# A change to a kernel

A Trainium2 kernel in raw Bass. Each change is traced through the code before it is run; then its result is given, and at the end why.

## The inputs

From the reference program:

~~~python
kernel_name = 'mk_adj_preln_d4_adj_r2_af1c97'
~~~

The reference program's inputs, by name, type and shape:

~~~text
x: float32 [1354, 256]
adj: float32 [1354, 1354]
L0_gnn_weight: float32 [256, 256]
L0_gnn_learnable_diag_1: float32 [256]
L0_gnn_bias: float32 [256]
L1_gnn_W_sa: float32 [256, 256]
L1_gnn_a_sa: float32 [1, 512]
L1_gnn_W_gcnb: float32 [256, 256]
L1_gnn_b_gcnb: float32 [256]
L1_gnn_Wa: float32 [1, 512]
L1_gnn_ba: float32 [1]
L1_gnn_Wb: float32 [1, 512]
L1_gnn_bb: float32 [1]
L2_gnn_W_stack: float32 [2, 256, 512]
L3_gnn_W1: float32 [256, 64]
L3_gnn_W2: float32 [64, 64]
L3_gnn_W3: float32 [256, 64]
L3_gnn_U1: float32 [2, 256, 256]
L3_gnn_U2: float32 [2, 256, 256]
L3_gnn_U3: float32 [2, 256, 256]
L3_gnn_gamma: float32 [256]
L3_gnn_beta: float32 [256]
~~~

## The kernel

This version passes the check below. Parts that the changes do not touch are left out, as marked.

~~~python
from contextlib import ExitStack
import concourse.bass as bass
from concourse import mybir
F32 = mybir.dt.float32
F32R = mybir.dt.float32r
U32 = mybir.dt.uint32
ALU = mybir.AluOpType
ACT = mybir.ActivationFunctionType
AX = mybir.AxisListType
P = 128
N = 1354
NT = -(-N // P)
NP = NT * P
D = 256
KB = D // P
BANK = 512
# ... lines 17 to 21 left out
PIECES = [(0, 4), (4, 8), (8, NT)]
BASE_BITS = 0x38000000
TOP_BIT = 26
SEARCH_BITS = 27
# ... lines 26 to 40 stand in the diff
        return
    eng.wait_ge(sem, value)
def pipeline(eng, *steps, peel=3, first=0, ring=2):
    def turn(t, place, static):
        for lag, step in steps:
# ... lines 46 to 57 left out
def later(step, first):
    def rest(t, place):
        if not isinstance(t, int) or t >= first:
            step(t, place)
    return rest
def each_tile(eng, step):
    with eng.Fori(0, NT, 1) as t:
        step(t)
def build(nc, x, adjT, w0, d0, b0, w_sa, a_sa, w_gc, b_gc, wa, ba, wb, bb, w_l2, w1, w2, w3, u1, u2, u3, gamma,
          beta, out):
    with ExitStack() as ctx:
        def sb(name, shape, dt=F32, at=ctx):
            return at.enter_context(nc.sbuf_tensor(name, shape, dt))
        def sem(name):
            return ctx.enter_context(nc.semaphore(name))
        X = sb("x_rows", [P, NT, D])
# ... lines 74 to 88 stand in the diff
        ident = sb("ident", [P, P])
        onezero = sb("onezero", [P, NT, 2])
        ticks = sb("ticks", [P, 40])
        bcast = sb("bcast", [P, D])
        stats = sb("stats", [P, NT, 6])
        mv = sb("mean_var", [P, NT, 2])
        var = sb("var_eps", [P, NT])
# ... lines 96 to 99 left out
        nmax, zsum, rz, rowsum, rrow, colsum, rcol = (small[:, k, :] for k in range(7))
        cut, mass, bits, cand, keep, zkept, rkept, target = (small[:, 7 + k, :] for k in range(8))
        den, rden, ra = (small[:, 15 + k, :] for k in range(3))
        nudged, relu_sum, sign_sum, upper, below, above, strict, ties, qlim, short, over, acc, open_, tied, bad = (
# ... lines 104 to 107 left out
        flags = sb("flags", [P, 3])
        real = sb("real_row", [P, 1])
        flag_i = sb("flag_int", [1, 3], U32)
# ... lines 111 to 117 left out
        raw = TMP[:, 0:KB * 520].rearrange("p (k n) -> p k n", k=KB)
# ... lines 119 to 121 left out
        with ExitStack() as scope:
            AT = sb("adj_t", [P, NT, NP], F32, scope)
# ... lines 124 to 132 left out
            with ExitStack() as s2:
                TH = sb("whs_t_hi", [P, 4, NP], F32R, s2)
                TL = sb("whs_t_lo", [P, 4, NP], F32R, s2)
# ... lines 136 to 147 stand in the diff
                TQH = sb("qk_t_hi", [P, 2, NP], F32R, s4)
                TQL = sb("qk_t_lo", [P, 2, NP], F32R, s4)
            with ExitStack() as s5:
# ... lines 151 to 156 left out
            VQH = sb("wqk_hi", [P, KB, D], F32R, scope)
# ... lines 158 to 163 left out
        SC = ctx.enter_context(nc.psum_tensor("scores", [P, 3 * BANK], F32))
        TP = ctx.enter_context(nc.psum_tensor("turned_ps", [P, 3 * BANK], F32))
        OUT = [ctx.enter_context(nc.psum_tensor(f"out{b}", [P, BANK], F32)) for b in range(2)]
        pbank = [[SC[:, 0:BANK], SC[:, BANK:2 * BANK], SC[:, 2 * BANK:]],
# ... lines 168 to 171 left out
        ld_adj, ld_small, ld_l1, ld_w, ld_late, stored = (sem(n) for n in (
            "ld_adj", "ld_small", "ld_l1", "ld_w", "ld_late", "stored"))
        consts = sem("consts")
        raw_ready = sem("raw_ready")
        w_hi, w_lo = sem("w_hi"), sem("w_lo")
        w12_t, w12_c, w12_m, w12_d = (sem(n) for n in ("w12_t", "w12_c", "w12_m", "w12_d"))
        var_ready, std_ready, norm_ready = sem("var_ready"), sem("std_ready"), sem("norm_ready")
        h_rows = sem("h_made")
        staged = sem("rows_staged")
        turned = sem("rows_turned")
        turn_hi, turn_lo = sem("turn_hi"), sem("turn_lo")
        projected = sem("projected")
        proj_hi, proj_read = sem("proj_hi"), sem("proj_read")
        strip_hi, strip_lo = sem("strip_hi"), sem("strip_lo")
        gathered, gather_read = sem("gathered"), sem("gather_read")
        q_staged, scored, maxed, exped = (sem(n) for n in ("q_staged", "scored", "maxed", "exped"))
        strip_turned, masked, kept = sem("strip_turned"), sem("masked"), sem("kept")
# ... lines 189 to 195 stand in the diff
        tie_step = {name: sem(f"tie_step_{name}") for name in KEEP}
        second_look = {name: sem(f"second_look_{name}") for name in KEEP}
        pads = sem("pads")
        col_sums = sem("col_sums")
        dve_done = sem("dve_done")
        fin, x_beta = sem("final_rows"), sem("x_plus_beta")
        dve_mid, dve_tail, dve_seq = (sem(n) for n in ("dve_mid", "dve_tail", "dve_seq"))
        fin_a = sem("final_scaled")
        block = ctx.enter_context(nc.Block())
        def w_rows(w):
            return w.rearrange("(k p) n -> p k n", p=P)
# ... lines 207 to 214 left out
                return t * P, P
            return None, 0
        def turned_products(t, r, banks):
# ... lines 218 to 223 stand in the diff
        def _(sp):
            for k, (t0, t1) in enumerate(PIECES):
                sp.dma_start(X[:, t0:t1, :],
                             x[t0 * P:t1 * P, :].rearrange("(t p) d -> p t d", p=P)).then_inc(ld_x[k], 16)
            sp.dma_start(d1[:, :], d0.rearrange("(k p) -> p k", p=P), allow_slow_non_contiguous=True).then_inc(ld_small, 16)
            sp.dma_start(bcast[:, :], b0.rearrange("(a n) -> a n", a=1).broadcast_to([P, D])).then_inc(ld_small, 16)
            sp.dma_start(raw[:, :, 0:D], w_rows(w0)).then_inc(ld_w, 16)
# ... lines 231 to 243 left out
            sp.wait_ge(turned, PJ["L1"] + NT)
            sp.dma_start(raw[:, :, 0:64], w_rows(w1)).then_inc(ld_w, 16)
            sp.dma_start(raw[0:64, 0, 64:128], w2).then_inc(ld_w, 16)
            sp.wait_ge(w12_m, 1)
            sp.dma_start(raw[:, :, 0:2 * D], w_rows(w_l2[0])).then_inc(ld_w, 16)
            sp.wait_ge(strip_lo, STR["L2a"] + NT)
            sp.wait_ge(strip_hi, STR["L2a"] + NT)
# ... lines 251 to 269 stand in the diff
                sp.dma_start(out[t0 * P:full * P, :].rearrange("(t p) d -> p t d", p=P),
                             Y[:, t0:full, :]).then_inc(stored, 16)
            sp.dma_start(out[full * P:N, :], Y[0:N - full * P, full, :]).then_inc(stored, 16)
# ... lines 273 to 280 stand in the diff
        def _(pool):
            pool.memset(ident[:, :], 0.0).then_inc(consts, 1)
            pool.memset(onezero[:, :, :], 0.0).then_inc(consts, 1)
# ... lines 284 to 286 left out
            pool.memset(onezero[:, :, 0:1], 1.0).then_inc(consts, 1)
            pool.memset(same_tile[:, :, 1:9], 1.0).then_inc(consts, 1)
            pool.memset(same_tile[:, :, 0:1], 0.0).then_inc(consts, 1)
            pool.affine_select(out=real[:, :], in_=onezero[:, 0, 1:2], compare_op=ALU.is_ge, fill=1.0,
                               base=-(N - (NT - 1) * P), pattern=[[0, 1]], channel_multiplier=1).then_inc(consts, 1)
            def lo_of_tmp(name, src):
                def step(t, b):
                    wait(pool, strip_hi, STR[name] + t + 1)
                    wait(pool, gathered, GA[name] + t - 1)
                    pool.tensor_tensor(SL[:, b, :, :], jrows(src[b]), SH[:, b, :, :].bitcast(F32),
                                       ALU.subtract).then_inc(strip_lo, 1)
                return step
            def stage_q(s0, kb, src_hi, src_lo, dst_hi, dst_lo):
                def step(t, b):
                    wait(pool, scored, s0 + t - 1)
                    pool.tensor_copy(dst_hi(b), src_hi[:, 0:kb, cols(t)])
                    pool.tensor_copy(dst_lo(b), src_lo[:, 0:kb, cols(t)]).then_inc(q_staged, 1)
# ... lines 304 to 306 left out
            def q_a(s0):
                return stage_q(s0, 1, TQH, TQL, lambda b: AQH[:, b:b + 1, :], lambda b: AQL[:, b:b + 1, :])
            for name in ("L2a", "L2b"):
# ... lines 310 to 319 stand in the diff
                pipeline(pool, (0, q_a(SCO[name])))
                if name == "A0":
                    pool.wait_ge(ld_late, 32)
# ... lines 323 to 325 left out
        def _(act):
            def split_w(name, dst, src):
                act.wait_ge(raw_ready, WPREP[name])
                act.activation(dst, src, ACT.Copy).then_inc(w_hi, 1)
# ... lines 330 to 333 left out
            def stage_norm(p0):
                def step(t, r):
                    wait(act, turned, p0 + t - 3)
                    act.activation(rows_in[:, r:r + 1, :], X[:, bass.ds(t, 1), :], ACT.Relu,
                                   bias=nmr[:, bass.ds(t, 1)], scale=rstd[:, bass.ds(t, 1)]).then_inc(staged, 1)
                return step
            def stage_copy(p0, src):
                def step(t, r):
                    wait(act, turned, p0 + t - 3)
                    act.activation(rows_in[:, r:r + 1, :], src[:, bass.ds(t, 1), :], ACT.Copy).then_inc(staged, 1)
                return step
            def turn(p0):
                def step(t, r):
                    wait(act, turned, p0 + t + 1)
                    wait(act, projected, p0 + t - 2 - r % 2)
                    act.activation(hT_H[:, :, r, :], turned_bank(r % 2), ACT.Copy).then_inc(turn_hi, 1)
                return step
            def evac(p0, *parts):
                def step(t, r):
                    wait(act, projected, p0 + t + 1)
                    ins = None
                    for part in parts:
                        done = part(t, r)
                        ins = ins if done is None else done
                    ins.then_inc(proj_hi, 1)
                return step
            def project_rows(p0, stage, *parts, peel=7, before=()):
                pipeline(act, (2, turn(p0)), (0, stage), *before, (4, evac(p0, *parts)), peel=peel, ring=RT)
            def turned_part(dst, banks):
                def part(t, r):
                    for c, n, src, which in turned_products(t, r, banks):
                        ins = act.activation(dst(c, n)[:, which, :], src, ACT.Copy)
                    return ins if turned_products(t, r, banks) else None
                return part
            def copy_part(dst, bank, c0, n, scale=None):
                def part(t, r):
                    b = r % 2
                    if scale is None:
                        return act.activation(dst(t), pbank[b][bank][:, c0:c0 + n], ACT.Copy)
# ... lines 373 to 383 stand in the diff
                    wait(act, gathered, GA[name] + t - 1)
                    act.activation(SH[:, b, :, :], jrows(src[b]), ACT.Copy).then_inc(strip_hi, 1)
                return step
            def exp_l2(s0):
                def step(t, b):
                    wait(act, maxed, s0 + t + 1)
                    wait(act, strip_turned, s0 + t - 1)
                    act.activation(expt[b][:, 0:N], SC[:, 0:N], ACT.Exp, bias=nmax[:, bass.ds(t, 1)],
                                   accum_out=zsum[:, bass.ds(t, 1)]).then_inc(exped, 1)
# ... lines 393 to 396 left out
            root("L0")
            act.wait_ge(w_lo, WPREP["L0"])
            project_rows(PJ["L0"], stage_norm(PJ["L0"]), copy_part(lambda t: F1[:, bass.ds(t, 1), 0:D], 0, D, D))
# ... lines 400 to 406 stand in the diff
            project_rows(
                PJ["L1"], stage_norm(PJ["L1"]), copy_part(lambda t: F1[:, bass.ds(t, 1), 0:D + 2], 0, 0, D + 2),
                copy_part(lambda t: SLB[:, cols(t)], 2, 0, P))
            act.wait_ge(projected, PJ["L1"] + NT)
            act.wait_ge(proj_read, PJ["L1"] + NT)
# ... lines 412 to 438 left out
            def norm_h(t, r=0):
                act.activation(H[:, bass.ds(t, 1), :], X[:, bass.ds(t, 1), :], ACT.Relu, bias=nmr[:, bass.ds(t, 1)],
                               scale=rstd[:, bass.ds(t, 1)]).then_inc(h_rows, 1)
            for name in ("L2a", "L2b"):
# ... lines 443 to 445 left out
                act.wait_ge(w_lo, WPREP[name])
                act.wait_ge(gathered, GA[name])
                project_rows(
                    PJ[name], stage_norm(PJ[name]) if name == "L2a" else stage_copy(PJ[name], H), copy_part(lambda t: FH[:, bass.ds(t, 1), 0:D], 0, 0, D),
                    turned_part(lambda c, n: TH[:, :, bass.ds(c, n)], 2),
                    before=[(1, norm_h)] if name == "L2a" else [])
                act.wait_ge(pads, 1)
# ... lines 453 to 480 stand in the diff
                    act.activation(E[:, bass.ds(t, 1), :], [SC, TP][b][:, 0:N], ACT.Exp, bias=nmax[:, bass.ds(t, 1)],
                                   accum_out=zsum[:, bass.ds(t, 1)]).then_inc(exped, 1)
                return step
            def coarse(name):
                out2 = UA[:, :, :].rearrange("p t d -> p (t d)")
                before = COARSE_BITS["A0"] if name == "A1" else 0
                with act.Fori(0, COARSE_BITS[name], 1) as i:
                    act.wait_ge(cand_ready, i + (before + 1))
                    for k in range(2 * ACT_TILES):
                        t = DVE_TILES + k // 2
                        if k >= 2:
                            act.wait_ge(act_step, i * (2 * ACT_TILES) + (before * 2 * ACT_TILES + k - 1))
                        act.activation(out2[:, (k % 2) * N:(k % 2 + 1) * N], E[:, t, :],
                                       [ACT.Relu, ACT.Sign][k % 2], bias=nudged[:, t:t + 1],
                                       accum_out=[relu_sum, sign_sum][k % 2][:, t:t + 1]).then_inc(act_step, 1)
            def strip_of_turned(name):
                def step(t, b):
                    wait(act, strip_turned, SCO[name] + t + 1)
# ... lines 499 to 506 stand in the diff
            act.wait_ge(gather_read, GA["A0"] + NT)
            act.wait_ge(w_lo, WPREP["L3a"])
            project_rows(
                PJ["L3a"], stage_copy(PJ["L3a"], UA), copy_part(lambda t: H[:, bass.ds(t, 1), :], 0, D, D),
# ... lines 511 to 516 stand in the diff
            act.activation(std[:, :], var[:, :], ACT.Sqrt).then_inc(std_ready, 1)
            act.wait_ge(norm_ready, NORM["end"])
            def last(t):
                act.activation(Y[:, bass.ds(t, 1), :], Y[:, bass.ds(t, 1), :], ACT.Identity,
                               bias=nmr[:, bass.ds(t, 1)], scale=rstd[:, bass.ds(t, 1)]).then_inc(fin_a, 1)
            each_tile(act, last)
        @block.tensor
        def _(pe):
# ... lines 525 to 535 left out
            def rows_times(r, dst, wh, wl, c0, n):
                terms = [(hT_H, wh), (hT_L, wh), (hT_H, wl)]
                for m, (left, right) in enumerate(terms):
                    for k in range(KB):
                        ins = pe.matmul(dst, left[:, k, r, :], right[:, k, c0:c0 + n], start=(m == 0 and k == 0),
                                        stop=(m == 2 and k == KB - 1))
                return ins
# ... lines 543 to 549 left out
            def turned_blocks(t, r, wh, wl, blocks):
                ins = None
                for k in range(blocks):
                    _, n = turned_width(t, r)
                    if n:
                        bank = pbank[r // 2][1 + k // 2]
# ... lines 556 to 558 left out
                def step(t, r):
                    wait(pe, turn_lo, p0 + t + 1)
                    wait(pe, turn_hi, p0 + t + 1)
                    wait(pe, proj_read, p0 + t - 1)
                    wait(pe, proj_hi, p0 + t - 1)
                    body(t, r).then_inc(projected, 1)
                return step
            def project_rows(p0, body, peel=7):
                pipeline(pe, (1, turn(p0)), (3, project(p0, body)), peel=peel, ring=RT)
            def gather(name, *groups):
# ... lines 569 to 579 left out
            def gather_adj(bank, features, t, n):
                for j in range(NT):
                    ins = pe.matmul(bank[:, 0:n], AT[:, j, cols(t)], features[:, j, 0:n], start=(j == 0),
                                    stop=(j == NT - 1))
                ins.then_inc(gathered, 1)
            def gather_l0(t, b):
                wait(pe, gather_read, GA["L0"] + t - 1)
                gather_adj(OUT[b], F1, t, D)
# ... lines 588 to 594 stand in the diff
                    pe.wait_ge(gather_read, GAL1A[t - 1])
                for j in range(NT):
                    ins = pe.matmul(OUT[1][:, 0:D + 1], jrows(l1_strip[t % 3])[:, j, :], F2[:, j, 0:D + 1],
                                    start=(j == 0), stop=(j == NT - 1))
                ins.then_inc(gathered, 1)
            def gather_whole(name):
                def step(t, b):
                    wait(pe, strip_hi, STR[name] + t + 1)
                    wait(pe, gather_read, GA[name] + t - 1)
                    for j in range(NT):
                        ins = pe.matmul(OUT[b][:, 0:D], KT[:, b, j, :], H[:, j, :], start=(j == 0), stop=(j == NT - 1))
                    ins.then_inc(gathered, 1)
# ... lines 607 to 619 left out
                def step(t, b):
                    wait(pe, exped, s0 + t + 1)
                    wait(pe, masked, m0 + t)
                    for j in range(NT):
                        ins = pe.transpose(TP[:, j * P:(j + 1) * P], expt[b][:, j * P:(j + 1) * P], ident[:, :])
                    ins.then_inc(strip_turned, 1)
# ... lines 626 to 637 left out
                def step(t, b):
                    wait(pe, kept, KEEP[name] + t + 1)
                    wait(pe, strip_hi, STR[name] + t - 1)
                    for j in range(NT):
                        ins = pe.transpose(turned_a[b][:, j, :], kept_t[b][:, j * P:(j + 1) * P], ident[:, :])
                    ins.then_inc(strip_turned, 1)
# ... lines 644 to 654 left out
            def proj_l1(t, r):
                bank = pbank[r % 2]
# ... lines 657 to 679 left out
            for name in ("L2a", "L2b"):
                pe.wait_ge(w_lo, WPREP[name])
                pe.wait_ge(w12_d, 1)
                pe.wait_ge(gather_read, GA[name])
                pe.wait_ge(masked, MSK[name])
                if name != "L2a":
                    pe.wait_ge(exped, SCO[name])
                project_rows(PJ[name], proj_l2)
# ... lines 688 to 706 stand in the diff
                return ins if both is None else both
            def proj_l3q(t, r):
                both = turned_blocks(t, r, VQH, VQL, 2)
                return both if both is not None else pe.transpose(pbank[r // 2][1][:, 0:P], ident[:, :], ident[:, :])
            project_rows(PJ["L3q"], proj_l3q)
            for name, pj in (("A0", "L3q"), ("A1", "L3a")):
# ... lines 713 to 722 stand in the diff
                    pe.wait_ge(gather_read, GA["A0"] + NT)
                    project_rows(PJ["L3a"], proj_l3a)
        @block.vector
        def _(dve):
            seq = [0]
            def then(ins):
                seq[0] += 1
                ins.then_inc(dve_seq, 1)
                dve.wait_ge(dve_seq, seq[0])
            base = {}
            def chain(s, per_tile):
                b0_ = base.get(id(s), 0)
                base[id(s)] = b0_ + NT * per_tile
                def link(t, k, ins):
                    ins.then_inc(s, 1)
                    dve.wait_ge(s, t * per_tile + (b0_ + k))
                return link
            def stat(t, src):
                return dve.bn_stats(stats[:, bass.ds(t, 1), :], src[:, bass.ds(t, 1), :])
            def norm_stats(name):
# ... lines 743 to 750 left out
            def split_w(name, dst, src, hi):
                dve.wait_ge(w_hi, WPREP[name])
                dve.tensor_tensor(dst, src, hi.bitcast(F32), ALU.subtract).then_inc(w_lo, 1)
            def turn(p0):
                def step(t, r):
                    wait(dve, turn_hi, p0 + t + 1)
                    wait(dve, projected, p0 + t - 2 - r % 2)
                    dve.tensor_tensor(hT_L[:, :, r, :], turned_bank(r % 2), hT_H[:, :, r, :].bitcast(F32),
                                      ALU.subtract).then_inc(turn_lo, 1)
# ... lines 760 to 764 left out
            def mark(s):
                tick().then_inc(s, 1)
            def evac(p0, body):
                def step(t, r):
                    wait(dve, projected, p0 + t + 1)
                    wait(dve, proj_hi, p0 + t + 1)
                    body(t, r).then_inc(proj_read, 1)
                return step
            def project_rows(p0, body, peel=7):
                pipeline(dve, (2, turn(p0)), (4, evac(p0, body)), peel=peel, ring=RT)
            def lo_of_turned(t, r, dst_lo, dst_hi, banks):
                ins = None
                for c, n, src, which in turned_products(t, r, banks):
                    ins = lo(dst_lo[:, which, bass.ds(c, n)], src, dst_hi[:, which, bass.ds(c, n)])
# ... lines 779 to 790 stand in the diff
                    body(t, b).then_inc(gather_read, 1)
                return step
            one = lambda a, t: a[:, bass.ds(t, 1)]
            row = lambda a, t, n=D: a[:, bass.ds(t, 1), 0:n]
# ... lines 795 to 857 left out
            def mask_l1(t):
                dve.wait_ge(e_raw, t + 1)
                e = jrows(l1_strip[t % 3])
                dve.scalar_tensor_tensor(out=e, in0=AT[:, :, cols(t)], scalar=0.0, in1=e, op0=ALU.not_equal,
                                         op1=ALU.mult).then_inc(masked, 1)
# ... lines 863 to 868 stand in the diff
                dve.wait_ge(gate_out, t + 1)
                dve.tensor_scalar(tab[:, t, :], tab[:, t, :], 1.0, None, ALU.add).then_inc(dve_tail, 1)
                dve.wait_ge(gathered, GAL1A[t])
                link_t(t, 2, dve.tensor_scalar(den[:, t:t + 1], OUT[1][:, D:D + 1], 1e-5, None, ALU.add))
                dve.tensor_tensor(den[:, t:t + 1], den[:, t:t + 1], tab[:, t, 0:1], ALU.mult).then_inc(dve_tail, 1)
# ... lines 874 to 878 left out
            def add_piece(k):
                t0, t1 = PIECES[k]
# ... lines 881 to 892 left out
            dve.wait_ge(ld_w, LD["L2a"])
            mark(raw_ready)
            split_w("L2a", WL[:, :, 0:2 * D], raw[:, :, 0:2 * D], WH[:, :, 0:2 * D])
            read_l1a(NT - 1)
            add_piece(0)
            add_piece(1)
# ... lines 899 to 904 stand in the diff
            ins.then_inc(pads, 1)
            mark(x_l1)
            for name in ("L2a", "L2b"):
                last = name == "L2b"
                if last:
                    dve.wait_ge(gather_read, GA["L2a"] + NT)
# ... lines 911 to 927 left out
                def read_l2(t, b):
# ... lines 929 to 934 left out
                    if last:
                        link2(t, 3, ins)
                        link2(t, 4, dve.tensor_tensor(row(X, t), row(X, t), row(H, t), ALU.add))
                        ins = stat(t, X)
# ... lines 939 to 993 stand in the diff
                return dve.memset(one(mass, t), 0.0) if both is None else both
            project_rows(PJ["L3q"], evac_l3q)
            dve.wait_ge(consts, 7)
            for name in ("A0", "A1"):
                def top_a(t, b):
                    wait(dve, scored, SCO[name] + t + 1)
# ... lines 1000 to 1007 left out
                def search(s, turns, base, own):
# ... lines 1009 to 1012 left out
                    def search_turn(i):
# ... lines 1014 to 1025 left out
                        first = done[0]
# ... lines 1027 to 1098 left out
                def mass_above(s, base, dst):
# ... lines 1100 to 1106 left out
                    dve.wait_ge(s, base + 4)
                    return base + 4
                def raise_flags(k, *rows):
                    for c, flag in enumerate(rows, k):
                        then(dve.tensor_tensor(flag[:, NT - 1:], flag[:, NT - 1:], real[:, :], ALU.mult))
                        then(dve.tensor_reduce(flags[:, c:c + 1], flag, AX.X, ALU.max))
# ... lines 1113 to 1119 stand in the diff
                seq[0] = look_below(dve_seq, seq[0])
                then(dve.tensor_tensor(open_, short, over, ALU.max))
                (unsettled,) = raise_flags(0, open_)
                with dve.If(unsettled >= 1):
# ... lines 1124 to 1181 left out
                then(tick())
                def keep_e(t, b):
                    wait(dve, strip_turned, SCO[name] + t - 1)
# ... lines 1185 to 1190 stand in the diff
                    wait(dve, kept, KEEP[name] + t + 1)
                    link_a(t, 1, dve.reciprocal(one(rkept, t), one(zkept, t)))
                    if name == "A0":
                        return dve.tensor_scalar(row(UA, t), OUT[b][:, 0:D], one(rkept, t), None, ALU.mult)
                    link_y(t, 1, dve.scalar_tensor_tensor(out=row(Y, t), in0=OUT[b][:, 0:D], scalar=one(rkept, t),
                                                          in1=row(Y, t), op0=ALU.mult, op1=ALU.add))
                    return stat(t, Y)
                pipeline(dve, (0, keep_e), (2, read(GA[name], read_a)),
# ... lines 1199 to 1204 stand in the diff
                    def evac_l3a(t, r):
                        b = r % 2
                        lo_of_turned(t, r, TQL, TQH, 1)
# ... lines 1208 to 1242 left out
~~~

## The check

Each version is built for the chip and then run in the instruction-level simulator with its race detector on. The run must end, and the outputs must be finite and agree with the reference within bounds. A version can fail by a data race, a semaphore race, a deadlock, NaN or inf, wrong values, a read of memory that it has not written, or a refusal by the build. The simulator fills memory that was never written with NaN and refuses most reads of bytes that still belong to an earlier tile. The race detector takes semaphore waits and drains, with what follows from them, as order. Queue order serves between TensorE's matmuls and transposes, except in the row-tile case below; on another engine it does not order a compute instruction's write after an earlier compute instruction's read, whatever the distance. It also counts as data races, when nothing orders them, two engines on one PSUM bank and 32-partition quadrant, reads included; two matmuls from different row tiles of one tiling mode into one bank and quadrant; and two Pool instructions in which different Q7 cores both read or both write the same 16 partitions, the cores being counted from each operand's start partition. A wait on an engine's compute instruction covers its earlier compute instructions. Most reads of SBUF or PSUM bytes last written under another tensor's name are refused, padding included.

## Change 1, to the kernel above

~~~diff
--- before.py
+++ after.py
@@ -26,15 +26,15 @@
 COARSE_BITS = {"A0": 5, "A1": 8}
 ACT_TILES = 4
 DVE_TILES = NT - ACT_TILES
-PJ = {name: NT * k for k, name in enumerate(["L0", "L1", "L2a", "L2b", "L3s", "L3q", "L3a"])}
-GA = {name: NT * k for k, name in enumerate(["L0", "L1b", "L1a", "L2a", "L2b", "L3s", "L3t", "A0", "A1"])}
-STR = {name: NT * k for k, name in enumerate(["L2a", "L2b", "L3s", "L3t", "A0", "A1"])}
+PJ = {name: NT * k for k, name in enumerate(["L0", "L1", "L2a", "L2b", "L3q", "L3a"])}
+GA = {name: NT * k for k, name in enumerate(["L0", "L1b", "L1a", "L2a", "L2b", "A0", "A1"])}
+STR = {name: NT * k for k, name in enumerate(["L2a", "L2b", "A0", "A1"])}
 GAL1A = [GA["L1b"] + 2 * t + 2 for t in range(NT)]
 GAL1B = [GA["L1b"] + 2 * t + 1 for t in range(NT)]
 SCO = {name: NT * k for k, name in enumerate(["L2a", "L2b", "A0", "A1"])}
 MSK = {name: NT * k for k, name in enumerate(["L1a", "L2a", "L2b"])}
 KEEP = {name: NT * k for k, name in enumerate(["A0", "A1"])}
-WPREP = {name: k + 1 for k, name in enumerate(["L0", "L1", "L1r", "L2a", "L2b", "L3s", "L3u", "L3q", "L3a"])}
+WPREP = {name: k + 1 for k, name in enumerate(["L0", "L1", "L1r", "L2a", "L2b", "L3q", "L3a"])}
 NORM = {name: k + 1 for k, name in enumerate(["L0", "L1", "L2", "L3", "end"])}
 def wait(eng, sem, value):
     if isinstance(value, int) and value <= 0:
@@ -74,15 +74,24 @@
         H = sb("h_rows", [P, NT, D])
         Y = sb("y_rows", [P, NT, D])
         with ExitStack() as whole:
-            F1 = sb("feat1", [P, NT, D + 2], F32, whole)
-            F2 = sb("feat2", [P, NT, D + 2], F32, whole)
+            F1 = sb("feat1", [P, NT, D + 3], F32, whole)
+            F2 = sb("feat2", [P, NT, D + 1], F32, whole)
+        with ExitStack() as whole:
+            FG = sb("feat_fb", [P, NT, 2 * D], F32, whole)
         FH = sb("feat_hi", [P, NT, D + 2], F32R)
         FL = sb("feat_lo", [P, NT, D + 2], F32R)
+        sb("feat_rest", [P, 16])
         with ExitStack() as whole:
             L1S = sb("e_strip", [P, 2, NP], F32, whole)
+            ADJ = sb("adj_strip", [P, 2, NT, P], F32, whole)
+        with ExitStack() as whole:
+            UR = sb("u_rows_fb", [P, 2, 2 * D], F32, whole)
+            UT = sb("u_turned_fb", [P, 2, 2 * KB, P], F32, whole)
         SH = sb("strip_hi_buf", [P, 2, NT, P], F32R)
         SL = sb("strip_lo_buf", [P, 2, NT, P], F32R)
         TMP = sb("tmp", [P, NP])
+        with ExitStack() as whole:
+            UW = sb("u_weights", [P, KB, 4 * D], F32, whole)
         WH = sb("w_hi_buf", [P, KB, 520], F32R)
         WL = sb("w_lo_buf", [P, KB, 520], F32R)
         W12 = sb("w12", [P, KB, 64])
@@ -136,12 +145,6 @@
                 QH = sb("q_hi", [P, 2, KB, P], F32R, s2)
                 QL = sb("q_lo", [P, 2, KB, P], F32R, s2)
                 vrow = sb("vrow", [P, D], F32, s2)
-            with ExitStack() as s3:
-                G2H = sb("feat3_hi", [P, NT, D], F32R, s3)
-                G2L = sb("feat3_lo", [P, NT, D], F32R, s3)
-                UG = sb("u_rows_l3", [P, NT, D], F32, s3)
-                VH = sb("v_hi", [P, KB, BANK], F32R, s3)
-                VL = sb("v_lo", [P, KB, BANK], F32R, s3)
         with ExitStack() as scope:
             E = sb("e_rows", [P, NT, N], F32, scope)
             with ExitStack() as s4:
@@ -189,7 +192,10 @@
         z_summed, scored_z, e_raw = sem("z_summed"), sem("lrelu_made"), sem("e_raw")
         gate_in, gate_out = sem("gate_in"), sem("gate_out")
         sig_out, x_l1 = sem("sig_out"), sem("x_l1")
-        adj_plus = sem("adj_plus")
+        ld_u, ld_strip = sem("ld_u"), [sem(f"ld_strip_{b}") for b in range(2)]
+        s_gathered, s_rows, s_turned, s_copied, s_product, s_out = (sem(n) for n in (
+            "s_gathered", "s_rows", "s_turned", "s_copied", "s_product", "s_out"))
+        t_gathered, t_parts, t_summed, t_done = (sem(n) for n in ("t_gathered", "t_parts", "t_summed", "t_done"))
         cand_ready, act_step = sem("cand_ready"), sem("act_step")
         flag_ready, flag_sum = sem("flag_ready"), sem("flag_sum")
         general = {name: sem(f"general_{name}") for name in KEEP}
@@ -218,6 +224,12 @@
             c, n = turned_width(t, r)
             return [(c, n, pbank[r // 2][1 + k][:, 0:2 * n].rearrange("p (k i) -> p k i", k=2),
                      slice(2 * k, 2 * k + 2)) for k in range(banks if n else 0)]
+        def s_half(t):
+            bank = pbank[0][t // 2] if t < 6 else TP[:, (t // 2 - 3) * BANK:(t // 2 - 2) * BANK]
+            return bank[:, (t % 2) * D:(t % 2 + 1) * D]
+        s_z, s_fg = OUT[1][:, 0:D], SC[:, 0:BANK]
+        def t_bank(t):
+            return [SC, TP][t % 6 // 3][:, (t % 3) * BANK:(t % 3 + 1) * BANK]
         def cols(t):
             return bass.ds(t * P, P)
         @block.sync
@@ -251,19 +263,26 @@
             sp.dma_start(raw[:, :, 0:2 * D], w_rows(w_l2[1])).then_inc(ld_w, 16)
             sp.wait_ge(strip_lo, STR["L2b"] + NT)
             sp.wait_ge(strip_hi, STR["L2b"] + NT)
-            sp.dma_start(raw[:, :, 0:D], w_rows(u1[0])).then_inc(ld_w, 16)
-            sp.dma_start(raw[:, :, D:2 * D], w_rows(u2[0])).then_inc(ld_w, 16)
-            sp.wait_ge(w_hi, WPREP["L3s"])
-            sp.wait_ge(w_lo, WPREP["L3s"])
-            sp.dma_start(raw[:, :, 0:D], w_rows(u1[1])).then_inc(ld_w, 16)
-            sp.dma_start(raw[:, :, D:2 * D], w_rows(u2[1])).then_inc(ld_w, 16)
-            sp.wait_ge(gathered, GA["L3t"] + NT)
             sp.dma_start(raw[:, :, 128:192], w_rows(w3)).then_inc(ld_w, 16)
+            sp.wait_ge(projected, PJ["L2b"] + NT)
+            for c, u in enumerate([u1[0], u2[0], u1[1], u2[1]]):
+                sp.dma_start(UW[:, :, c * D:(c + 1) * D], w_rows(u)).then_inc(ld_u, 16)
+            sp.wait_ge(gather_read, GA["L2b"] + NT)
             sp.dma_start(gam[:, :], gamma.rearrange("(a n) -> a n", a=1).broadcast_to([P, D])).then_inc(ld_late, 16)
             sp.dma_start(bet[:, :], beta.rearrange("(a n) -> a n", a=1).broadcast_to([P, D])).then_inc(ld_late, 16)
+            def adj_strips(read):
+                for t in range(NT):
+                    if t >= 2:
+                        sp.wait_ge(read, t - 1)
+                    sp.dma_start(ADJ[:, t % 2, :, :], adjT[:, t * P:(t + 1) * P].rearrange("(j p) i -> p j i", p=P)
+                                 ).then_inc(ld_strip[t % 2], 16)
+            sp.wait_ge(projected, PJ["L3q"] + NT)
+            adj_strips(s_gathered)
             sp.wait_ge(strip_turned, SCO["A0"] + NT)
             sp.dma_start(raw[:, :, 0:D], w_rows(u3[0])).then_inc(ld_w, 16)
             sp.dma_start(raw[:, :, D:2 * D], w_rows(u3[1])).then_inc(ld_w, 16)
+            sp.wait_ge(projected, PJ["L3a"] + NT)
+            adj_strips(t_gathered)
             for k, (t0, t1) in enumerate(PIECES):
                 sp.wait_ge(fin, k + 1)
                 full = min(t1, N // P)
@@ -273,8 +292,7 @@
             sp.wait_ge(stored, 16 * (len(PIECES) + 1))
         LD = {}
         n = 0
-        for name, count in (("L0", 1), ("L1", 6), ("L1r", 2), ("L2a", 1), ("L2b", 1), ("L3s", 2), ("L3u", 2),
-                            ("L3q", 1), ("L3a", 2)):
+        for name, count in (("L0", 1), ("L1", 6), ("L1r", 2), ("L2a", 1), ("L2b", 1), ("L3q", 1), ("L3a", 2)):
             n += 16 * count
             LD[name] = n
         @block.gpsimd
@@ -310,10 +328,6 @@
                 pool.wait_ge(proj_read, PJ[name] + NT)
                 pool.wait_ge(proj_hi, PJ[name] + NT)
                 pipeline(pool, (0, q_l2(SCO[name])), (2, lo_of_tmp(name, [TMP, TMP])))
-            pool.wait_ge(masked, MSK["L2b"] + NT)
-            for t in range(NT):
-                ins = pool.tensor_tensor(AT[:, t, t * P:(t + 1) * P], AT[:, t, t * P:(t + 1) * P], ident[:, :], ALU.add)
-            ins.then_inc(adj_plus, 1)
             for name, pj in (("A0", "L3q"), ("A1", "L3a")):
                 pool.wait_ge(proj_read, PJ[pj] + NT)
                 pool.wait_ge(proj_hi, PJ[pj] + NT)
@@ -373,11 +387,6 @@
                     return act.activation(dst(t), pbank[b][bank][:, c0:c0 + n], ACT.Copy,
                                           scale=scale[:, bass.ds(t, 1)])
                 return part
-            def hi_of_adj(name):
-                def step(t, b):
-                    wait(act, gathered, GA[name] + t - 1)
-                    act.activation(SH[:, b, :, :], AT[:, :, cols(t)], ACT.Copy).then_inc(strip_hi, 1)
-                return step
             def hi_of_tmp(name, src):
                 def step(t, b):
                     wait(act, masked, MSK[name] + t + 1)
@@ -400,7 +409,8 @@
             act.wait_ge(projected, PJ["L0"] + NT)
             split_w("L1", WH[:, :, 0:D + 6 + D], raw[:, :, 0:D + 6 + D])
             act.activation(WrH[:, :, :], wlr[:, :, 0:1].broadcast_to([P, KB, P]), ACT.Copy).then_inc(w_hi, 1)
-            act.activation(F2[:, :, D:D + 2], onezero[:, :, :], ACT.Copy)
+            act.activation(F2[:, :, D:D + 1], onezero[:, :, 0:1], ACT.Copy)
+            act.activation(F1[:, :, D + 2:D + 3], onezero[:, :, 0:1], ACT.Copy)
             act.wait_ge(gathered, GA["L0"] + NT)
             root("L1")
             act.wait_ge(w_lo, WPREP["L1r"])
@@ -453,28 +463,13 @@
                 act.wait_ge(projected, PJ[name] + NT)
                 pipeline(act, (0, exp_l2(SCO[name])), (1, hi_of_tmp(name, [TMP, TMP])))
             act.wait_ge(gathered, GA["L2b"] + NT)
-            act.wait_ge(adj_plus, 1)
-            for t in range(2):
-                hi_of_adj("L3s")(t, t)
+            act.wait_ge(gather_read, GA["L2b"] + NT)
+            split_w("L3q", VQH[:, :, :], raw[:, :, 0:D])
             root("L3")
-            each_tile(act, norm_h)
-            split_w("L3s", WH[:, :, 0:2 * D], raw[:, :, 0:2 * D])
-            pipeline(act, (0, hi_of_adj("L3s")), first=2)
-            split_w("L3u", VH[:, :, :], raw[:, :, 0:2 * D])
-            act.wait_ge(gather_read, GA["L3s"] + NT)
-            act.wait_ge(gate_in, NT + 1)
-            act.wait_ge(w_lo, WPREP["L3u"])
-            project_rows(
-                PJ["L3s"], stage_copy(PJ["L3s"], UG), copy_part(lambda t: FH[:, bass.ds(t, 1), 0:D], 1, 0, D, rrow),
-                copy_part(lambda t: G2H[:, bass.ds(t, 1), :], 1, D, D, rcol))
-            act.wait_ge(projected, PJ["L3s"] + NT)
-            pipeline(act, (0, hi_of_adj("L3t")))
-            split_w("L3q", VQH[:, :, :], raw[:, :, 0:D])
-            act.wait_ge(gather_read, GA["L3t"] + NT)
             act.wait_ge(w_lo, WPREP["L3q"])
             project_rows(
-                PJ["L3q"], stage_copy(PJ["L3q"], H), lambda t, r: act.activation(relu_sum[:, bass.ds(t, 1)], var[:, bass.ds(t, 1)], ACT.Copy),
-                turned_part(lambda c, n: TQH[:, :, bass.ds(c, n)], 1))
+                PJ["L3q"], stage_norm(PJ["L3q"]), lambda t, r: act.activation(relu_sum[:, bass.ds(t, 1)], var[:, bass.ds(t, 1)], ACT.Copy),
+                turned_part(lambda c, n: TQH[:, :, bass.ds(c, n)], 1), before=[(1, norm_h)])
             def exp_a(s0):
                 def step(t, b):
                     wait(act, maxed, s0 + t + 1)
@@ -499,8 +494,43 @@
                     wait(act, gathered, GA[name] + t - 1)
                     act.activation(KT[:, b, :, :], turned_a[b], ACT.Copy).then_inc(strip_hi, 1)
                 return step
+            def s_scaled(t):
+                act.wait_ge(s_gathered, min(t + 2 - t % 2, NT))
+                if t >= 2:
+                    act.wait_ge(s_turned, t - 1)
+                act.activation(UR[:, t % 2, 0:D], s_half(t), ACT.Copy, scale=rrow[:, t:t + 1])
+                act.activation(UR[:, t % 2, D:2 * D], s_half(t), ACT.Copy, scale=rcol[:, t:t + 1]).then_inc(s_rows, 1)
+            def s_copy(t):
+                act.wait_ge(s_turned, t + 1)
+                if t >= 2:
+                    act.wait_ge(s_product, 2 * (t - 1))
+                act.activation(UT[:, t % 2, :, :], OUT[0][:, :].rearrange("p (k i) -> p k i", k=2 * KB),
+                               ACT.Copy).then_inc(s_copied, 1)
+            def s_outs(t):
+                for k, (dst, src) in enumerate([(Y[:, t, :], s_z), (FG[:, t, :], s_fg)]):
+                    act.wait_ge(s_product, 2 * t + k + 1)
+                    act.activation(dst, src, ACT.Copy).then_inc(s_out, 1)
+            def t_scaled(t):
+                act.wait_ge(t_gathered, t + 1)
+                if t >= 2:
+                    act.wait_ge(t_summed, t - 1)
+                act.activation(UR[:, t % 2, 0:D], t_bank(t)[:, 0:D], ACT.Copy, scale=rrow[:, t:t + 1])
+                act.activation(UR[:, t % 2, D:2 * D], t_bank(t)[:, D:2 * D], ACT.Copy,
+                               scale=rcol[:, t:t + 1]).then_inc(t_parts, 1)
+            def t_out(t):
+                act.wait_ge(t_summed, t + 1)
+                act.activation(Y[:, t, :], OUT[0][:, 0:D], ACT.Copy).then_inc(t_done, 1)
             pipeline(act, (0, exp_a(SCO["A0"])))
             coarse("A0")
+            s_scaled(0)
+            s_scaled(1)
+            s_copy(0)
+            for t in range(NT):
+                if t + 2 < NT:
+                    s_scaled(t + 2)
+                if t + 1 < NT:
+                    s_copy(t + 1)
+                s_outs(t)
             act.wait_ge(projected, PJ["L3q"] + NT)
             pipeline(act, (0, strip_of_turned("A0")))
             split_w("L3a", WH[:, :, 0:2 * D], raw[:, :, 0:2 * D])
@@ -511,6 +541,12 @@
                 turned_part(lambda c, n: TQH[:, :, bass.ds(c, n)], 1))
             pipeline(act, (0, exp_a(SCO["A1"])))
             coarse("A1")
+            t_scaled(0)
+            t_scaled(1)
+            for t in range(NT):
+                t_out(t)
+                if t + 2 < NT:
+                    t_scaled(t + 2)
             act.wait_ge(projected, PJ["L3a"] + NT)
             pipeline(act, (0, strip_of_turned("A1")))
             act.wait_ge(var_ready, NORM["end"])
@@ -588,7 +624,7 @@
             def gather_l1b(t):
                 if t >= 1:
                     pe.wait_ge(gather_read, GAL1B[t - 1])
-                gather_adj(OUT[0], F1, t, D + 2)
+                gather_adj(OUT[0], F1, t, D + 3)
             def gather_l1a(t):
                 pe.wait_ge(masked, t + 1)
                 if t >= 1:
@@ -688,19 +724,56 @@
                 pe.wait_ge(proj_read, PJ[name] + NT)
                 pe.wait_ge(proj_hi, PJ[name] + NT)
                 pipeline(pe, (0, scores_l2(SCO[name])), (1, turn_l2(SCO[name], MSK[name])), (2, gather(name, one)))
-            pe.wait_ge(adj_plus, 2)
-            pipeline(pe, (0, gather("L3s", (0, FH, FL, D + 2))))
-            pe.wait_ge(w_lo, WPREP["L3u"])
-            pe.wait_ge(gather_read, GA["L3s"] + NT)
-            def proj_l3s(t, r):
-                rows_times(r, pbank[r % 2][0], WH, WL, 0, 2 * D)
-                return rows_times(r, pbank[r % 2][1], VH, VL, 0, 2 * D)
-            project_rows(PJ["L3s"], proj_l3s)
-            pe.wait_ge(proj_read, PJ["L3s"] + NT)
-            pe.wait_ge(proj_hi, PJ["L3s"] + NT)
-            pipeline(pe, (0, gather("L3t", one, (D, G2H, G2L, D))))
+            def gather_s(t):
+                pe.wait_ge(ld_strip[t % 2], 16 * (t // 2 + 1))
+                for j in range(NT):
+                    pe.matmul(s_half(t), ADJ[:, t % 2, j, :], H[:, j, :], start=(j == 0), stop=False)
+                pe.matmul(s_half(t), ident[:, :], H[:, t, :], start=False, stop=True).then_inc(s_gathered, 1)
+            def turn_s(t):
+                pe.wait_ge(s_rows, t + 1)
+                if t >= 1:
+                    pe.wait_ge(s_copied, t)
+                for k in range(2 * KB):
+                    ins = pe.transpose(OUT[0][:, k * P:(k + 1) * P], UR[:, t % 2, k * P:(k + 1) * P], ident[:, :])
+                ins.then_inc(s_turned, 1)
+            def project_s(t):
+                pe.wait_ge(s_copied, t + 1)
+                if t >= 1:
+                    pe.wait_ge(s_out, 2 * t - 1)
+                for c in range(2):
+                    for k in range(KB):
+                        pe.matmul(s_z, UT[:, t % 2, KB * c + k, :], UW[:, k, c * D:(c + 1) * D],
+                                  start=(c == 0 and k == 0), stop=False)
+                pe.matmul(s_z, ident[:, :], H[:, t, :], start=False, stop=True).then_inc(s_product, 1)
+                if t >= 1:
+                    pe.wait_ge(s_out, 2 * t)
+                for c in range(2):
+                    for k in range(KB):
+                        ins = pe.matmul(s_fg[:, c * D:(c + 1) * D], UT[:, t % 2, KB * c + k, :],
+                                        UW[:, k, (c + 2) * D:(c + 3) * D], start=(k == 0), stop=(k == KB - 1))
+                ins.then_inc(s_product, 1)
+            def gather_t(t):
+                pe.wait_ge(ld_strip[t % 2], 16 * ([NT - NT // 2, NT // 2][t % 2] + t // 2 + 1))
+                if t >= 6:
+                    pe.wait_ge(t_parts, t - 5)
+                for j in range(NT):
+                    pe.matmul(t_bank(t), ADJ[:, t % 2, j, :], FG[:, j, :], start=(j == 0), stop=False)
+                pe.matmul(t_bank(t), ident[:, :], FG[:, t, :], start=False, stop=True).then_inc(t_gathered, 1)
+            def sum_t(t):
+                pe.wait_ge(t_parts, t + 1)
+                if t >= 1:
+                    pe.wait_ge(t_done, t)
+                acc = OUT[0][:, 0:D]
+                pe.matmul(acc, ident[:, :], UR[:, t % 2, 0:D], start=True, stop=False)
+                pe.matmul(acc, ident[:, :], UR[:, t % 2, D:2 * D], start=False, stop=False)
+                pe.matmul(acc, ident[:, :], Y[:, t, :], start=False, stop=True).then_inc(t_summed, 1)
+            def raised(name, k):
+                c0, c1 = [(0, 1), (1, 3)][k]
+                pe.wait_ge(flag_ready, 2 * (name == "A1") + k + 1)
+                pe.matmul(OUT[1][0:1, c0:c1], onezero[:, 0, 0:1], flags[:, c0:c1], start=True,
+                          stop=True).then_inc(flag_sum, 1)
             pe.wait_ge(w_lo, WPREP["L3q"])
-            pe.wait_ge(gather_read, GA["L3t"] + NT)
+            pe.wait_ge(gather_read, GA["L2b"] + NT)
             def proj_l3a(t, r):
                 ins = rows_times(r, pbank[r % 2][0], WH, WL, 0, 2 * D)
                 both = turned_blocks(t, r, VQH, VQL, 2)
@@ -713,10 +786,31 @@
                 pe.wait_ge(proj_read, PJ[pj] + NT)
                 pe.wait_ge(proj_hi, PJ[pj] + NT)
                 pipeline(pe, (0, scores_a(SCO[name])))
-                for k, (c0, c1) in enumerate([(0, 1), (1, 3)]):
-                    pe.wait_ge(flag_ready, 2 * (name == "A1") + k + 1)
-                    pe.matmul(OUT[0][0:1, c0:c1], onezero[:, 0, 0:1], flags[:, c0:c1], start=True,
-                              stop=True).then_inc(flag_sum, 1)
+                pe.wait_ge(exped, SCO[name] + NT)
+                if name == "A0":
+                    pe.wait_ge(h_rows, 2 * NT)
+                    for t in range(NT):
+                        gather_s(t)
+                    pe.wait_ge(ld_u, 16 * 4)
+                    turn_s(0)
+                    for t in range(NT):
+                        if t + 1 < NT:
+                            turn_s(t + 1)
+                        project_s(t)
+                    pe.wait_ge(s_out, 2 * NT)
+                    raised(name, 0)
+                    raised(name, 1)
+                else:
+                    for t in range(6):
+                        gather_t(t)
+                    for t in range(NT):
+                        if t + 6 < NT:
+                            gather_t(t + 6)
+                        sum_t(t)
+                        if t == 2:
+                            raised(name, 0)
+                    raised(name, 1)
+                    pe.wait_ge(t_done, NT)
                 pipeline(pe, (0, turn_a(name)), (1, gather_whole(name)))
                 if name == "A0":
                     pe.wait_ge(w_lo, WPREP["L3a"])
@@ -779,12 +873,6 @@
                 return ins
             def lo(dst, src, hi):
                 return dve.tensor_tensor(dst, src, hi.bitcast(F32), ALU.subtract)
-            def lo_of_adj(name):
-                def step(t, b):
-                    wait(dve, strip_hi, STR[name] + t + 1)
-                    wait(dve, gathered, GA[name] + t - 1)
-                    lo(SL[:, b, :, :], AT[:, :, cols(t)], SH[:, b, :, :]).then_inc(strip_lo, 1)
-                return step
             def read(g0, body):
                 def step(t, b):
                     wait(dve, gathered, g0 + t + 1)
@@ -863,6 +951,7 @@
             def read_l1b(t):
                 dve.wait_ge(gathered, GAL1B[t])
                 dve.tensor_tensor(tab[:, t, :], OUT[0][:, D:D + 2], vab[:, t, 0:2], ALU.add).then_inc(gate_in, 1)
+                dve.tensor_copy(rowsum[:, t:t + 1], OUT[0][:, D + 2:D + 3])
                 dve.tensor_tensor(U1B[:, t, :], OUT[0][:, 0:D], bgc[:, :], ALU.add).then_inc(gather_read, 1)
             link_t = chain(dve_tail, 5)
             def read_l1a(t):
@@ -899,6 +988,8 @@
             add_piece(2)
             mark(dve_done)
             dve.wait_ge(dve_done, 1)
+            then(dve.tensor_scalar(rowsum, rowsum, 1.0, 1e-12, ALU.add, ALU.max))
+            then(dve.reciprocal(rrow, rowsum))
             norm_stats("L2")
             for b in range(2):
                 ins = dve.memset(expt[b][:, N:NP], 0.0)
@@ -939,55 +1030,11 @@
                     return ins
                 pipeline(dve, (0, top), (1, mask), (2, read(GA[name], read_l2)))
             dve.wait_ge(gather_read, GA["L2b"] + NT)
-            norm_stats("L3")
-            dve.tensor_copy(FH[:, :, D:D + 2], onezero[:, :, :])
-            dve.tensor_scalar(FL[:, :, D:D + 2], onezero[:, :, :], 0.0, None, ALU.mult)
-            dve.wait_ge(ld_w, LD["L3s"])
-            mark(raw_ready)
-            for t in range(2):
-                lo_of_adj("L3s")(t, t)
-            for t0, t1 in PIECES:
-                dve.wait_ge(h_rows, NT + t1)
-                then(dve.tensor_copy(FH[:, t0:t1, 0:D], H[:, t0:t1, :]))
-                then(lo(FL[:, t0:t1, 0:D], H[:, t0:t1, :], FH[:, t0:t1, 0:D]))
-            mark(adj_plus)
-            split_w("L3s", WL[:, :, 0:2 * D], raw[:, :, 0:2 * D], WH[:, :, 0:2 * D])
-            def read_l3s(t, b):
-                dve.tensor_copy(one(rowsum, t), OUT[b][:, D:D + 1])
-                return dve.tensor_copy(row(UG, t), OUT[b][:, 0:D])
-            pipeline(dve, (0, later(lo_of_adj("L3s"), 2)), (1, read(GA["L3s"], read_l3s)))
-            dve.wait_ge(ld_w, LD["L3u"])
-            mark(raw_ready)
-            dve.wait_ge(gather_read, GA["L3s"] + NT)
-            then(dve.tensor_scalar(rowsum, rowsum, 1e-12, None, ALU.max))
-            dve.reciprocal(rrow, rowsum).then_inc(gate_in, 1)
-            dve.wait_ge(gate_in, NT + 1)
-            split_w("L3u", VL[:, :, :], raw[:, :, 0:2 * D], VH[:, :, :])
-            link_s = chain(dve_tail, 1)
-            def evac_l3s(t, r):
-                b = r % 2
-                dve.scalar_tensor_tensor(out=row(FL, t), in0=pbank[b][1][:, 0:D], scalar=one(rrow, t),
-                                         in1=row(FH, t).bitcast(F32), op0=ALU.mult, op1=ALU.subtract)
-                dve.scalar_tensor_tensor(out=row(G2L, t), in0=pbank[b][1][:, D:2 * D], scalar=one(rcol, t),
-                                         in1=row(G2H, t).bitcast(F32), op0=ALU.mult, op1=ALU.subtract)
-                link_s(t, 1, dve.scalar_tensor_tensor(out=row(Y, t), in0=pbank[b][0][:, 0:D], scalar=one(rrow, t),
-                                                      in1=row(H, t), op0=ALU.mult, op1=ALU.add))
-                return dve.scalar_tensor_tensor(out=row(Y, t), in0=pbank[b][0][:, D:2 * D], scalar=one(rcol, t),
-                                                in1=row(Y, t), op0=ALU.mult, op1=ALU.add)
-            project_rows(PJ["L3s"], evac_l3s)
-            dve.wait_ge(proj_read, PJ["L3s"] + NT)
-            link_t3 = chain(dve_tail, 1)
-            def read_l3t(t, b):
-                link_t3(t, 1, dve.scalar_tensor_tensor(out=row(Y, t), in0=OUT[b][:, 0:D], scalar=one(rrow, t),
-                                                       in1=row(Y, t), op0=ALU.mult, op1=ALU.add))
-                return dve.scalar_tensor_tensor(out=row(Y, t), in0=OUT[b][:, D:2 * D], scalar=one(rcol, t),
-                                                in1=row(Y, t), op0=ALU.mult, op1=ALU.add)
-            pipeline(dve, (0, lo_of_adj("L3t")), (1, read(GA["L3t"], read_l3t)))
-            dve.wait_ge(gather_read, GA["L3t"] + NT)
             dve.wait_ge(ld_w, LD["L3q"])
             dve.tensor_copy(raw[:, :, 0:64], W12[:, :, :])
             dve.memset(raw[:, :, 64:128], 0.0)
             dve.memset(raw[:, :, 192:256], 0.0).then_inc(raw_ready, 1)
+            norm_stats("L3")
             split_w("L3q", VQL[:, :, :], raw[:, :, 0:D], VQH[:, :, :])
             def evac_l3q(t, r):
                 both = lo_of_turned(t, r, TQL, TQH, 1)
@@ -1113,7 +1160,7 @@
                     mark(flag_ready)
                     m = len(rows)
                     dve.wait_ge(flag_sum, 2 * n + min(k, 1) + 1)
-                    then(dve.tensor_copy(flag_i[:, k:k + m], OUT[0][0:1, k:k + m]))
+                    then(dve.tensor_copy(flag_i[:, k:k + m], OUT[1][0:1, k:k + m]))
                     return [dve.value_load(flag_i[0:1, c:c + 1], min_val=0, max_val=P) for c in range(k, k + m)]
                 then(dve.memset(tied, 0.0))
                 then(dve.memset(bad, 0.0))
@@ -1185,6 +1232,8 @@
                     dve.scalar_tensor_tensor(out=kept_t[b][:, 0:N], in0=E[:, bass.ds(t, 1), :], scalar=one(upper, t),
                                              in1=E[:, bass.ds(t, 1), :], op0=ALU.is_ge, op1=ALU.mult,
                                              accum_out=one(zkept, t)).then_inc(kept, 1)
+                if name == "A1":
+                    dve.wait_ge(t_done, NT)
                 link_a = chain(dve_tail, 1)
                 link_y = chain(dve_mid, 1) if name == "A1" else None
                 def read_a(t, b):
@@ -1199,6 +1248,7 @@
                          peel=NT)
                 dve.wait_ge(gather_read, GA[name] + NT)
                 if name == "A0":
+                    dve.wait_ge(s_out, 2 * NT)
                     dve.wait_ge(ld_w, LD["L3a"])
                     mark(raw_ready)
                     split_w("L3a", WL[:, :, 0:2 * D], raw[:, :, 0:2 * D], WH[:, :, 0:2 * D])
~~~

### Trace

1. Hunks in order.
- Constants: PJ, GA, STR and WPREP lose L3s, L3t and L3u.
- SBUF: F1 is 259 wide and F2 257. New aliases: FG over FH/FL, ADJ over SL, UR/UT over SH, UW over WH/WL. Scope s3 goes.
- Semaphores: ld_u, ld_strip[2], and the s_ and t_ sets; adj_plus goes.
- Helpers: s_half, s_z, s_fg, t_bank.
- SP: UW loads, gam/bet earlier, two rounds of adj strips. LD shrinks.
- Pool: no identity add into AT.
- ACT: ones column in F1, L3q from stage_norm plus norm_h, then s_ and t_ steps after each coarse.
- PE: 259-column L1b gather; gather_s, turn_s, project_s, gather_t, sum_t; flag sums move to OUT[1].
- DVE: rowsum read in L1b, rrow early, L3s/L3t work removed, flag copy from OUT[1], waits on t_done and s_out.

2. Byte overlays, with NT = 11 and NP = 1408. F1 is 11396 B and F2 11308, 22704 together; FH and FL are 11352 each, also 22704. With 32-byte rounding F1+F2 is 22752 and FH+FL 22720; `feat_rest` adds 64, so F1+F2 stay inside. FG is 22528. L1S is 11264, equal to SH, so ADJ (11264) lies on SL. UR and UT are 4096 each, inside SH. UW is 8192 against 8320 for WH+WL. There is no space problem; s3 only frees space.

3. Are old readers finished at each overlay's first write?
- UW: SP has `sp.wait_ge(projected, PJ["L2b"] + NT)`, so PE has read WH/WL.
- ADJ: SP waits projected L3q, issued by PE after the L2b gather that reads SL.
- - UT, FG: ACT waited `gathered, GA["L2b"] + NT` long before; UR's first write waits `s_gathered`, which PE raises after its L3q projection.

In reverse, ACT rewrites WH after `s_product` 22, and DVE rewrites WL after `dve.wait_ge(s_out, 2 * NT)`. FG is filled for all 11 tiles under its own name before gather_t. Closed.

4. Counts. PJ L3q = 44, L3a = 55. GA A0 = 55, A1 = 66; the s and t gathers use their own semaphores. STR A0 = 22, with strip_hi raised 11 per L2 pass. WPREP L3q = 6: raw_ready marks are L0, L1, L1r, L2a, L2b, L3q. LD L3q adds one DMA, matching the lone w3 load. `chain` computes its base from the calls made, so dropping link_s and link_t3 drops increments and offsets alike.

5. Row sums. F1 column 258 receives ones; PE gathers `D + 3` = 259 columns, within one bank. DVE copies column D+2 before the instruction carrying gather_read, so PE cannot overwrite it. After dve_done, rowsum becomes max(rowsum + 1, 1e-12), the same as the old sum over AT + I. `then` waits between it and the reciprocal. The 2-column L1 projection copy does not touch column 258.

6. L3q start. DVE order is ld_w, three raw writes, raw_ready, norm_stats, split_w. ACT order is split_w, root. ACT's split needs only raw_ready; DVE's norm_stats can need ACT's root, which follows the split; DVE's split needs w_hi 6, already given. There is no cycle. Does ACT overwrite H under a DVE read? `act.wait_ge(gather_read, GA["L2b"] + NT)` precedes it. PE waits the same gather_read before reusing OUT and the projection banks. h_rows reaches 22, as PE waits. The interior of norm_stats and root is left out.

7. Strip loads. Round one: t=0 and t=1 load at once; t=2 waits s_gathered 1, t=10 waits 9. PE waits 16 at t=0, 32 at t=2, 96 at t=10. At most one load per semaphore is in flight, because tile t-2 was gathered after its wait. Round two begins after projected 66; the bases are 6 even and 5 odd loads, so t=0 waits 112, t=1 waits 96, t=10 waits 192. These match.

8. gather_s banks. Tiles 0..5 use SC banks 0..2 in halves; 6..10 use TP 0..2. The start of tile 1 clears the bits of tile 0's bank, but tile 0 is complete and the Trainium skill's PSUM page says only bits are cleared, not data. Does ACT read one half while PE writes the other? `min(t + 2 - t % 2, NT)` gives 2, 2, 4, ..., 11, so the pair is done first. The exped wait precedes the first write, covering the score reads.

9. s loop. PE turn_s(0) needs s_rows 1; ACT has scaled 0 and 1, then copies 0 at s_turned 1. PE t=0: turn_s(1) needs rows 2, copied 1; project_s(0) needs copied 1. s_fg is SC bank 0, formerly tiles 0 and 1; copied 1 follows both scalings on ACT. ACT t=0: scaled(2) at turned 1, copy(1) at turned 2, outs at product 1 and 2. Middle, t=5: PE turn_s(6) needs rows 7 and copied 6; project_s(5) needs s_out 9, then 10. ACT copy(6) needs product 10, all of tile 4, freeing UT slot 0. Last, t=10: project needs s_out 19 and 20; outs wait 21 and 22. No cycle appears.

10. Values. z is rrow·U·u1[0] + rcol·U·u2[0] + H; FG is rrow·U·u1[1] beside rcol·U·u2[1]. Row scaling commutes with the right-hand product. The extra ident matmul supplies the diagonal of AT + I. Order in `UW` is u1[0], u2[0], u1[1], u2[1], matching `(c + 2) * D`.

11. t loop. Six tiles fill six banks. gather_t(6) waits t_parts 1, its bank's reader. sum_t(0) needs parts 1; ACT t_out(0), then t_scaled(2) at summed 1 reuses UR slot 0. At t=5 no further gather is issued after tile 10, which was issued at t=4 with parts 5. sum_t(10) needs parts 11, done 10. Each moving operand in gather_t is 512 fp32, exactly one bank. Y[t] is read by PE before t_out writes it, through t_summed; DVE touches Y after `dve.wait_ge(t_done, NT)`.

12. Flags. In A0, could PE wait for DVE while ACT needs PE? ACT's coarse needs only cand_ready from DVE; the s phase does not need DVE, and raised comes after s_out 22. DVE waits flag_sum meanwhile and resumes. In A1 raised(0) follows sum_t(2), and flag_ready 3 depends on the search, not on t_done. OUT[1] is unused by the t steps. Raised(1) waits a mark that DVE issues after its first `then`-guarded copy. Later gather_whole writes OUT[1] only after kept, after DVE's flag reads. The inside of the `If` is left out.

13. Remaining aliases. gam/bet now load after gather_read 55, when L2b's scores, masks and gathers are finished. The placement of KT and kept_t is left out; nothing printed puts them over ADJ, UR or FG. adjT's padded extent is also unprinted, though AT has NP columns and x is loaded to NT·P.

14. Weighing: no fault was found. The riskiest new access is project_s writing s_fg over the first gathered halves in SC bank 0; `pe.wait_ge(s_copied, t + 1)`, with ACT's s_scaled(0) and s_scaled(1) before s_copy(0), closes it. What remains is doubt over unprinted allocations. The forecast is that the version passes.

Verdict before the run: it passes the check (chance of passing: 82 in 100).

### Result

The version passed the check. It also gave the right result on a Trainium2 chip.

## Why change 1 passed

A near version failed with a semaphore race:

~~~text
SemaphoreRace: PE (I-4320) waits for semaphore $147 ld_strip >= 16, which can be met by SP (I-100) (incremented it to 16) and also by SP (I-101) (incremented it to 32): on hardware the wait may pass after either.
~~~

From that version to this one (the hunks that bear on the fault; 7 others are left out):

~~~diff
--- before.py
+++ after.py
@@ -193,5 +193,5 @@
         gate_in, gate_out = sem("gate_in"), sem("gate_out")
         sig_out, x_l1 = sem("sig_out"), sem("x_l1")
-        ld_u, ld_strip = sem("ld_u"), sem("ld_strip")
+        ld_u, ld_strip = sem("ld_u"), [sem(f"ld_strip_{b}") for b in range(2)]
         s_gathered, s_rows, s_turned, s_copied, s_product, s_out = (sem(n) for n in (
             "s_gathered", "s_rows", "s_turned", "s_copied", "s_product", "s_out"))
@@ -271,17 +271,17 @@
             sp.dma_start(gam[:, :], gamma.rearrange("(a n) -> a n", a=1).broadcast_to([P, D])).then_inc(ld_late, 16)
             sp.dma_start(bet[:, :], beta.rearrange("(a n) -> a n", a=1).broadcast_to([P, D])).then_inc(ld_late, 16)
-            def adj_strips(read, base):
+            def adj_strips(read):
                 for t in range(NT):
                     if t >= 2:
                         sp.wait_ge(read, t - 1)
                     sp.dma_start(ADJ[:, t % 2, :, :], adjT[:, t * P:(t + 1) * P].rearrange("(j p) i -> p j i", p=P)
-                                 ).then_inc(ld_strip, 16)
+                                 ).then_inc(ld_strip[t % 2], 16)
             sp.wait_ge(projected, PJ["L3q"] + NT)
-            adj_strips(s_gathered, 0)
+            adj_strips(s_gathered)
             sp.wait_ge(strip_turned, SCO["A0"] + NT)
             sp.dma_start(raw[:, :, 0:D], w_rows(u3[0])).then_inc(ld_w, 16)
             sp.dma_start(raw[:, :, D:2 * D], w_rows(u3[1])).then_inc(ld_w, 16)
             sp.wait_ge(projected, PJ["L3a"] + NT)
-            adj_strips(t_gathered, NT)
+            adj_strips(t_gathered)
             for k, (t0, t1) in enumerate(PIECES):
                 sp.wait_ge(fin, k + 1)
@@ -726,5 +726,5 @@
                 pipeline(pe, (0, scores_l2(SCO[name])), (1, turn_l2(SCO[name], MSK[name])), (2, gather(name, one)))
             def gather_s(t):
-                pe.wait_ge(ld_strip, 16 * (t + 1))
+                pe.wait_ge(ld_strip[t % 2], 16 * (t // 2 + 1))
                 for j in range(NT):
                     pe.matmul(s_half(t), ADJ[:, t % 2, j, :], H[:, j, :], start=(j == 0), stop=False)
@@ -739,16 +739,20 @@
             def project_s(t):
                 pe.wait_ge(s_copied, t + 1)
-                for c, (dst, sides) in enumerate([(s_z, (0, 1)), (s_f, (0,)), (s_g, (1,))]):
-                    if t >= 1:
-                        pe.wait_ge(s_out, 3 * t - 2 + c)
-                    for n, (side, k) in enumerate((side, k) for side in sides for k in range(KB)):
-                        block = side if c == 0 else c + 1
-                        ins = pe.matmul(dst, UT[:, t % 2, KB * side + k, :], UW[:, k, block * D:(block + 1) * D],
-                                        start=(n == 0), stop=(c > 0 and k == KB - 1))
-                    if c == 0:
-                        ins = pe.matmul(dst, ident[:, :], H[:, t, :], start=False, stop=True)
-                    ins.then_inc(s_product, 1)
+                if t >= 1:
+                    pe.wait_ge(s_out, 2 * t - 1)
+                for c in range(2):
+                    for k in range(KB):
+                        pe.matmul(s_z, UT[:, t % 2, KB * c + k, :], UW[:, k, c * D:(c + 1) * D],
+                                  start=(c == 0 and k == 0), stop=False)
+                pe.matmul(s_z, ident[:, :], H[:, t, :], start=False, stop=True).then_inc(s_product, 1)
+                if t >= 1:
+                    pe.wait_ge(s_out, 2 * t)
+                for c in range(2):
+                    for k in range(KB):
+                        ins = pe.matmul(s_fg[:, c * D:(c + 1) * D], UT[:, t % 2, KB * c + k, :],
+                                        UW[:, k, (c + 2) * D:(c + 3) * D], start=(k == 0), stop=(k == KB - 1))
+                ins.then_inc(s_product, 1)
             def gather_t(t):
-                pe.wait_ge(ld_strip, 16 * (NT + t + 1))
+                pe.wait_ge(ld_strip[t % 2], 16 * ([NT - NT // 2, NT // 2][t % 2] + t // 2 + 1))
                 if t >= 6:
                     pe.wait_ge(t_parts, t - 5)
~~~

The most fragile place is the strip prefetch. `adj_strips` issues tiles 0 and 1 with no wait between them, and `if t >= 2:` holds back only later ones. The line that keeps it right is `.then_inc(ld_strip[t % 2], 16)`, matched by `pe.wait_ge(ld_strip[t % 2], 16 * (t // 2 + 1))`.

With one semaphore, tile 0's wait for 16 could be met by either DMA. The message says this: PE (I-4320) waits for `ld_strip >= 16`, which SP (I-100) and SP (I-101) can both meet; these are likely the loads of tiles 0 and 1. The message shows the ambiguity, and the Trainium skill's DMA page agrees: two DMAs in flight on one semaphore can fill each other's count, so slots that are in flight together and waited for separately each need their own.

With a semaphore per slot, tile 2's load waits `s_gathered` 1, after PE's wait for tile 0, so only one load per semaphore is outstanding. The second round starts after `projected` 66, with 6 even and 5 odd loads counted, so its first waits are 112 and 96.

The near version also made three products a tile, `s_z`, `s_f` and `s_g`, where this version makes two, `s_z` and `s_fg`. The PSUM places of the near version's products are among the hunks left out, and its message says nothing of them.

The trace in hindsight. The forecast was right. Step 7 decided it: "At most one load per semaphore is in flight" is exactly what the near version lacked, and its waits recount to 16, 32, 96, then 112, 96, 192. Step 8's paired wait (2, 2, 4, up to 11) and step 9's bank order also hold.

Step 5 is false in "The 2-column L1 projection copy": `copy_part` there copies `D + 2` = 258 columns, 0 to 257, so column 258 is still untouched.

Step 14 ranked `s_fg` as the riskiest access; the demonstrated fault lay at the strip loads, closed in step 7.

Steps 6, 12 and 13 rested partly on left-out lines: the interior of `norm_stats` and `root`, the `If` body, and the placement of `KT` and `kept_t`. The pass settles those doubts for this check, and the chip run gave the right result.

To carry over. When a change prefetches DMA loads into two alternating slots, check that loads which may be in flight together and are waited for separately have their own semaphores, and that the next load on each is ordered after the consumer's wait or after the completion of the loads which that wait counts. Recount the bases if the semaphores carry over into a second round.
